# A change to a kernel

A Trainium2 kernel in raw Bass. Each change is traced through the code before it is run; then its result is given, and at the end why.

## The inputs

The reference program's inputs, by name, type and shape:

~~~text
x: float32 [4, 512, 512]
ctx_1024: float32 [4, 512, 256]
fside_BxSx2_0: float32 [4, 512, 2]
L0_xattn_Wq: float32 [128, 256]
L0_xattn_bq: float32 [128]
L0_xattn_Wk: float32 [128, 256]
L0_xattn_bk: float32 [128]
L0_ffn_gate_w: float32 [8, 512]
L0_ffn_gate_proj: float32 [8, 352, 512]
L0_ffn_up_proj: float32 [8, 352, 512]
L0_ffn_down_proj: float32 [8, 512, 352]
L1_xattn_Wq: float32 [512, 512]
L1_xattn_Wkv: float32 [256, 1024]
L1_xattn_Wout: float32 [512, 512]
L1_xattn_bout: float32 [512]
L1_ffn_Wg: float32 [1408, 512]
L1_ffn_Wu: float32 [1408, 512]
L1_ffn_Wd: float32 [512, 1408]
L1_ffn_Wr: float32 [8, 512]
L1_ffn_Ag: float32 [8, 16, 512]
L1_ffn_Bg: float32 [8, 1408, 16]
L1_ffn_Au: float32 [8, 16, 512]
L1_ffn_Bu: float32 [8, 1408, 16]
L1_ffn_Ad: float32 [8, 16, 1408]
L1_ffn_Bd: float32 [8, 512, 16]
~~~

## The kernel

This version passes the check below. Parts that the changes do not touch are left out, as marked.

~~~python
import numpy as np
import concourse.bass as bass
from concourse import mybir
FP32 = mybir.dt.float32
FP32R = mybir.dt.float32r
ALU = mybir.AluOpType
ACT = mybir.ActivationFunctionType
AXIS_X = mybir.AxisListType.X
P = 128
B, S, D = 4, 512, 512
TOKENS = B * S
TILES = TOKENS // P
TPB = S // P
DK = D // P
CTX = 256
CK = CTX // P
QK0 = 128
# ... lines 18 to 24 stand in the diff
ROPE_BASE = 10000.0
HI, LO = 0, 1
def ds(start, size):
    return bass.ds(start, size)
def fp32(ap):
    return ap.bitcast(FP32)
def product(nc, out, pairs):
    passes = [(l[a], r[b]) for l, r in pairs for a, b in ((HI, HI), (HI, LO), (LO, HI))]
    last = None
    for i, (l, r) in enumerate(passes):
        last = nc.tensor.matmul(out, l, r, start=(i == 0), stop=(i == len(passes) - 1))
    return last
def add_product(nc, out, l, r, start=False):
    last = None
    for i, (a, b) in enumerate(((HI, HI), (HI, LO), (LO, HI))):
        last = nc.tensor.matmul(out, l[a], r[b], start=(start and i == 0), stop=True, skip_group_check=True)
    return last
class TokenNorm:
    def __init__(self, nc, ctx, tag, stats):
        sb = lambda name, shape: ctx.enter_context(nc.sbuf_tensor(f"{tag}_{name}", shape, FP32))
        self.stats = stats
        self.moments = sb("moments", [P, TILES, 2])
        self.var, self.std, self.rstd = (sb(name, [P, TILES]) for name in ("var", "std", "rstd"))
        sem = lambda name: ctx.enter_context(nc.semaphore(f"{tag}_{name}"))
        self.var_ready = sem("var_ready")
        self.std_ready = sem("std_ready")
        self.xn_ready = sem("xn_ready")
# ... lines 52 to 59 left out
def token_rstd(nc, dve, n):
    dve.wait_ge(n.std_ready, 1)
    nc.vector.reciprocal(n.rstd[:], n.std[:])
    nc.vector.drain()
# ... lines 64 to 69 left out
class Split:
    def __init__(self, nc, ctx, tag):
        sem = lambda name: ctx.enter_context(nc.semaphore(f"{tag}_{name}"))
        self.filled = sem("filled")
        self.hi_done = sem("hi_done")
        self.split = sem("split")
# ... lines 76 to 81 left out
def transposes(nc, s, bank, ins, ident):
    last = None
    at = 0
    for a in ins:
        rows, cols = a.shape[0], a.shape[1]
        last = nc.tensor.transpose(bank[0:cols, at:at + rows], a, ident[0:rows, 0:rows])
        at += rows
    last.then_inc(s.filled, 1)
def phase_attention0(nc, io, x, ident, stats):
# ... lines 91 to 93 left out
    with ExitStack() as ctx:
        def sb(name, shape, dt=FP32):
# ... lines 96 to 103 stand in the diff
        wT = sb("wT", [P, 2, 2, CK, P], FP32R)
        ctx_raw = sb("ctx_raw", [P, TPB, CTX])
        ctxT = sb("ctxT", [P, 2, CK, S], FP32R)
        xnT = sb("xnT", [P, 2, DK, S], FP32R)
# ... lines 108 to 117 left out
        xn = sb("xn", [P, TPB, D])
# ... lines 119 to 123 left out
        w_in, x_in, ctx_in = sem("w_in"), sem("x_in"), sem("ctx_in")
# ... lines 125 to 130 left out
        FIRST_JOBS, JOBS = 1 + CK, 2 * TPB + CK
        block = ctx.enter_context(nc.Block())
# ... lines 133 to 137 left out
        def _(pool):
            nc.gpsimd.memset(ident[:], 0.0).then_inc(ident_ready, 1)
            pool.wait_ge(ident_ready, 1)
            nc.gpsimd.affine_select(out=ident[:], in_=ident[:], compare_op=ALU.not_equal, fill=1.0, base=0,
                                    pattern=[[-1, P]], channel_multiplier=1).then_inc(ident_ready, 1)
# ... lines 143 to 347 left out
    for source, top, hot in ((logits, t.top1, t.hot1), (t.rest, t.top2, t.hot2)):
# ... lines 349 to 362 left out
class TopTwo:
    def __init__(self, nc, ctx, tag, tiles, experts):
        def sb(name, shape):
            return ctx.enter_context(nc.sbuf_tensor(f"{tag}_{name}", shape, FP32))
        self.score, self.rest, self.hot1, self.hot2 = (
            sb(name, [P, tiles, experts]) for name in ("score", "rest", "hot1", "hot2"))
        self.top1, self.top2, self.best, self.gap, self.e, self.w1, self.w2, self.den = (
            sb(name, [P, tiles]) for name in ("top1", "top2", "best", "gap", "e", "w1", "w2", "den"))
# ... lines 371 to 381 stand in the diff
        def ps(name, shape):
            return ctx.enter_context(nc.psum_tensor(f"m_{name}", shape, FP32))
        def sem(name):
            return ctx.enter_context(nc.semaphore(f"m_{name}"))
        xnT = sb("xnT", [P, 2, DK, TOKENS], FP32R)
        gw_raw = sb("gw_raw", [E0, D])
        gwT = sb("gwT", [P, 2, DK, E0], FP32R)
        rl = sb("rl", [P, S])
# ... lines 390 to 406 stand in the diff
        y_ps = [ps(f"y{i}", [P, D]) for i in range(3)]
        prep_ps = ps("prep", [P, D])
# ... lines 409 to 415 stand in the diff
        gate_ready, up_ready, silu_done, hid_done, hid_hi, hid_split = (
            sem("gate_ready"), sem("up_ready"), sem("silu_done"), sem("hid_done"), sem("hid_hi"), sem("hid_split"))
# ... lines 418 to 450 stand in the diff
                pe.wait_ge(prep_.split, job)
                transposes(nc, prep_, prep_ps, prep_views(j, part)[0], ident)
# ... lines 453 to 475 left out
            with pe.Fori(1, NB) as b:
# ... lines 477 to 480 left out
                tile(b, TPB - 1)
# ... lines 482 to 526 stand in the diff
                _, psum, (hi, lo) = prep_views(j, part, bank)
                split_hi(nc, act, prep_, job, hi, psum)
# ... lines 529 to 539 left out
            with act.Fori(1, NB) as b:
                for k in range(TPB - 1):
                    tile(b, k)
# ... lines 543 to 569 stand in the diff
                _, psum, (hi, lo) = prep_views(j, part, bank)
                split_lo(nc, dve, prep_, job, lo, psum, hi)
# ... lines 572 to 595 left out
            with dve.Fori(1, NB - 1) as b:
                tiles(b)
# ... lines 598 to 606 stand in the diff
            nc.vector.tensor_tensor(t.gap[:], t.top2[:], t.top1[:], ALU.subtract).then_inc(gap_ready, 1)
# ... lines 608 to 612 left out
            nc.vector.tensor_tensor(t.w2[:], t.e[:], t.w1[:], ALU.mult)
            nc.vector.drain()
            wide = lambda a: a[:].unsqueeze(2).to_broadcast([P, TILES, E0])
# ... lines 616 to 667 stand in the diff
PAD = 32
def scratch(nc):
    def dram(name, shape, dt):
        return nc.dram_tensor(name, shape, dt, kind="Internal").ap()
# ... lines 672 to 676 left out
class OddBatch:
    def __init__(self, nc, ctx):
        self.qkT = [ctx.enter_context(nc.sbuf_tensor(f"q_qkT{i}1", [P, 2, QK_TILES, S], FP32R)) for i in range(2)]
        self.stored = ctx.enter_context(nc.semaphore("q_odd_stored"))
def store_qk(sp, scr, qkT, batch, stored, which=range(STORES)):
    for j in which:
        i, block_row, ht = j // (3 * QK_TILES), j // QK_TILES % 3, j % QK_TILES
        part = ((HI, HI, LO), (HI, LO, HI))[i][block_row]
        to = scr["qk"[i]][ds(batch * HEADS, HEADS), block_row * HD:(block_row + 1) * HD, :]
        sp.dma_start(to[ht * (P // HD):(ht + 1) * (P // HD)], fp32(qkT[i][:, part, ht, :])).then_inc(stored, DMA)
def phase_qkv1(nc, io, x, ident, stats, odd):
# ... lines 688 to 700 left out
    with ExitStack() as ctx:
        def sb(name, shape, dt=FP32):
            return ctx.enter_context(nc.sbuf_tensor(f"q_{name}", shape, dt))
        def ps(name, shape):
            return ctx.enter_context(nc.psum_tensor(f"q_{name}", shape, FP32))
        def sem(name):
            return ctx.enter_context(nc.semaphore(f"q_{name}"))
        wq_raw = sb("wq_raw", [P, DK, D])
        wkv_raw = sb("wkv_raw", [P, CK, 2 * D])
        wq = sb("wq", [P, 2, DK, D], FP32R)
        wkv = sb("wkv", [P, 2, CK, 2 * D], FP32R)
        pos = sb("pos", [P, TILES, AX])
# ... lines 713 to 716 left out
        xn = [sb(f"xn{i}", [P, D]) for i in range(2)]
        xnT = [sb(f"xnT{i}", [P, 2, DK, P], FP32R) for i in range(2)]
# ... lines 719 to 723 left out
        vpad = [sb(f"vpad{i}", [P, HEADS, PAD]) for i in range(2)]
        zeros = sb("zeros", [P, 2, S])
        n = TokenNorm(nc, ctx, "qn", stats)
        in_ps = [ps("xnt", [P, D]), ps("ctxt", [P, S])]
        turn_ps = [ps(f"turn{i}", [P, S]) for i in range(2)]
# ... lines 729 to 736 stand in the diff
        out_q = [sem("out_q0"), odd.stored]
        out_v = [sem(f"out_v{i}") for i in range(2)]
        PAIR = 2 * TPB
# ... lines 740 to 748 stand in the diff
            store(0, 0)
            with sp.Fori(1, B // 2) as pair:
                store(pair - 1, 1)
# ... lines 752 to 757 left out
        def _(pe):
            with pe.Fori(0, B // 2) as pair:
# ... lines 760 to 770 left out
                def turn(t):
                    for i in range(2):
                        job = 2 * (pair * PAIR + t) + i
                        pe.wait_ge(rot_done, job + 1)
                        pe.wait_ge(turn_.split, job)
# ... lines 776 to 782 stand in the diff
                        inputs(t + 1)
                    pe.wait_ge(in_.split, 2 * tile + 3)
# ... lines 785 to 790 stand in the diff
                    product(nc, v_ps[t % 2][:], [([ctxT[t % 2][:, h, k, :] for h in (HI, LO)],
                                                  [wkv[:, h, k, D:2 * D] for h in (HI, LO)]) for k in range(CK)]).then_inc(v_ready, 1)
                    if t:
                        turn(t - 1)
# ... lines 795 to 807 stand in the diff
                act.dma_start(ctx_raw[:], ctx_dram[:, ds(pair * PAIR, PAIR), :]).then_inc(ctx_in, DMA)
                def inputs(t):
                    for i, to in enumerate((xnT, ctxT)):
# ... lines 811 to 821 left out
                for t in range(PAIR):
# ... lines 823 to 826 left out
                    act.wait_ge(out_v[t % 2], (pair * (PAIR // 2) + t // 2) * DMA)
                    nc.scalar.activation(vpad[t % 2][:, :, 0:HD], v_ps[t % 2][:].rearrange("p (h c) -> p h c", h=HEADS),
# ... lines 829 to 834 stand in the diff
            for i in range(2):
                nc.gpsimd.memset(vpad[i][:], 0.0).then_inc(pads_set, 1)
            nc.gpsimd.memset(zeros[:], 0.0).then_inc(pads_set, 1)
            pool.wait_ge(pads_set, 3)
# ... lines 839 to 844 stand in the diff
                    for i in range(2):
                        pool.wait_ge(rope_done, 2 * tile + i + 1)
# ... lines 847 to 862 stand in the diff
                nc.vector.tensor_scalar(ang4[:, :, :, j], pos[:], FREQS[j], None, ALU.mult)
            nc.vector.drain()
            nc.vector.tensor_scalar(turns[:], ang[:], float(1.0 / TWO_PI), ROUND, ALU.mult, ALU.add)
# ... lines 866 to 868 left out
            source = ang
            for part in (c1, c2, c3):
                nc.vector.scalar_tensor_tensor(out=red[:], in0=turns[:], scalar=-part, in1=source[:], op0=ALU.mult, op1=ALU.add)
                nc.vector.drain()
                source = red
# ... lines 874 to 878 left out
            nc.vector.drain()
            nc.vector.tensor_scalar(mag[:], mag[:], -1.0, float(np.pi / 2), ALU.mult, ALU.add).then_inc(red_ready, 1)
            dve.wait_ge(trig_ready, 2)
# ... lines 882 to 891 stand in the diff
                        blocks = (DK, CK)[i]
                        split_lo(nc, dve, in_, 2 * (pair * PAIR + t) + i, to[t % 2][:, LO],
# ... lines 894 to 902 left out
                for t in range(PAIR):
# ... lines 904 to 917 left out
                    if t + 2 < PAIR:
                        dve.wait_ge(in_.filled, 2 * tile + 1)
                        normalise_tile(nc, n, x, tile + 2, xn[t % 2][:])
                    if t:
# ... lines 922 to 928 stand in the diff
    SCALE = 1.0 / float(np.sqrt(HD))
    with ExitStack() as ctx:
        def sb(name, shape, dt=FP32):
            return ctx.enter_context(nc.sbuf_tensor(f"r_{name}", shape, dt))
        def ps(name, shape):
            return ctx.enter_context(nc.psum_tensor(f"r_{name}", shape, FP32))
        def sem(name):
            return ctx.enter_context(nc.semaphore(f"r_{name}"))
# ... lines 937 to 949 left out
        PLACES = KT * GROUP + 2
        SHIFT_PLACE, OUT_PLACE = GROUP, 2 * GROUP + 1
# ... lines 952 to 965 left out
        block = ctx.enter_context(nc.Block())
# ... lines 967 to 987 left out
        def _(pool):
            set_slot(nc.gpsimd.memset, 0, (1,), lambda done: pool.wait_ge(slot_set_pool, done))
            for s in range(1, RING):
                set_slot(nc.gpsimd.memset, s, (0, 1), lambda done: pool.wait_ge(slot_set[s], done))
            pool.wait_ge(bout_in, DMA)
            with pool.Fori(0, TILES) as tile:
                nc.gpsimd.tensor_tensor(x[:, ds(tile, 1), :], x[:, ds(tile, 1), :],
                                        bout[:].rearrange("p (a c) -> p a c", a=1), ALU.add)
        @block.sync
        def _(sp):
# ... lines 998 to 1006 left out
            def shifts(g, s):
                sp.wait_ge(shift_copied, g + 1)
                for h in range(GROUP):
                    row = 64 * (h % 2) + 3 * HD
                    sp.dma_start(fp32(qS[s][row:row + 2, h // 2, :]), fp32(shiftT[s % 2][2 * h:2 * h + 2, :])).then_inc(shift_in[s], DMA)
            sp.wait_ge(slot_set[0], CONST_ROWS // 2)
            sp.wait_ge(slot_set_pool, CONST_ROWS // 2)
# ... lines 1014 to 1019 stand in the diff
            load(2, 2)
# ... lines 1021 to 1145 left out
        def _(dve):
# ... lines 1147 to 1170 left out
            def step(g, i, s, first, left):
# ... lines 1172 to 1175 left out
                        normalise(g - 1)
                if left >= 2:
# ... lines 1178 to 1184 stand in the diff
            return ctx.enter_context(nc.sbuf_tensor(f"o_{name}", shape, dt))
        def ps(name, shape):
# ... lines 1187 to 1205 stand in the diff
                pe.wait_ge(t_.split, tile + 2)
                pe.wait_ge(y_added, tile)
                product(nc, y_ps[t % 2][:], [([aT[t % 2][:, h, k, :] for h in (HI, LO)],
                                              [w[:, h, k, :] for h in (HI, LO)]) for k in range(DK)]).then_inc(y_ready, 1)
            with pe.Fori(0, B) as b:
                for t in range(TPB):
                    tile = b * TPB + t
                    pe.wait_ge(rows_ready, tile + 1)
# ... lines 1214 to 1227 stand in the diff
                    act.wait_ge(t_.filled, tile - 1 if t else b * TPB)
                    nc.scalar.activation(rows[t % 2][:].rearrange("p (g c) -> p g c", g=HEADS // GROUP),
                                         attn[:, ds(b * (HEADS // GROUP), HEADS // GROUP), t * GROUP:(t + 1) * GROUP, :]
                                         .rearrange("p g a c -> p g (a c)"), ACT.Copy).then_inc(rows_ready, 1)
                    split_hi(nc, act, t_, tile, aT[t % 2][:, HI], tp[t % 2][:].rearrange("p (k c) -> p k c", k=DK))
        @block.vector
# ... lines 1234 to 1241 stand in the diff
                                        x[:, ds(tile, 1), :], ALU.add).then_inc(y_added, 1)
# ... lines 1243 to 1256 left out
def phase_rope1(nc, io, x, ident, stats):
    from contextlib import ExitStack
    with ExitStack() as ctx:
# ... lines 1260 to 1267 stand in the diff
    NF = DFF // P
    HALVES = 2
    CH = B // HALVES
    HT, HTOK = CH * TPB, CH * S
    STEPS = NF * CH
    PREP = 4
    USES = TPB + 2
    gate_dram, up_dram, down_dram = io["L1_ffn_Wg"], io["L1_ffn_Wu"], io["L1_ffn_Wd"]
    out_dram = io["out"].rearrange("b (t p) d -> p (b t) d", p=P)
    with ExitStack() as ctx:
        def sb(name, shape, dt=FP32):
            return ctx.enter_context(nc.sbuf_tensor(f"f_{name}", shape, dt))
        def ps(name, shape):
            return ctx.enter_context(nc.psum_tensor(f"f_{name}", shape, FP32))
        def sem(name):
            return ctx.enter_context(nc.semaphore(f"f_{name}"))
        xnT = sb("xnT", [P, 2, DK, HTOK], FP32R)
# ... lines 1285 to 1288 left out
        gate_raw, up_raw, down_raw = sb("gate_raw", [P, D]), sb("up_raw", [P, D]), sb("down_raw", [P, DK, P])
        lora_raw = sb("lora_raw", [P, 3, P])
        gateT = [sb(f"gateT{s}", [P, 2, DK, P], FP32R) for s in range(2)]
        upT = [sb(f"upT{s}", [P, 2, DK, P], FP32R) for s in range(2)]
        downT = [sb(f"downT{s}", [P, 2, D], FP32R) for s in range(2)]
# ... lines 1294 to 1301 left out
        hidS = [sb(f"hidS{c}", [P, 3, 2, S], FP32R) for c in range(2)]
# ... lines 1303 to 1307 left out
        xn = work[:, 0:4, :]
        n = TokenNorm(nc, ctx, "fn", stats)
        t = TopTwo(nc, ctx, "ft", HT, E1)
        g_ps = [ps(f"g{c}", [P, S]) for c in range(CH)]
        u_ps = [ps(f"u{c}", [P, S]) for c in range(CH)]
        prep_ps = ps("prep", [P, S])
        y_ps = [ps(f"y{i}", [P, S]) for i in range(3)]
        c_, xt_, prep_ = Split(nc, ctx, "fc"), Split(nc, ctx, "fx"), Split(nc, ctx, "fp")
        am_ = Split(nc, ctx, "fa")
        const_in, raw_in = sem("const_in"), sem("raw_in")
        router_ready, router_copied, logits_ready, logits_done = (
            sem("router_ready"), sem("router_copied"), sem("logits_ready"), sem("logits_done"))
# ... lines 1320 to 1323 left out
        silu_done, hid_done, hid_hi, hid_split = sem("silu_done"), sem("hid_done"), sem("hid_hi"), sem("hid_split")
        y_ready, y_added = sem("y_ready"), sem("y_added")
# ... lines 1326 to 1330 left out
        block = ctx.enter_context(nc.Block())
        def first_bank(job):
            return (prep_ps, y_ps[2])[job % 2]
# ... lines 1334 to 1343 left out
        def prep_views(s, part, bank=prep_ps):
# ... lines 1345 to 1389 left out
            def prep(h, f, s, part):
                job = (h * NF + f) * PREP + part
                if part == 0:
                    pe.wait_ge(raw_in, (h * NF + f + 1) * LOADS * DMA)
                pe.wait_ge(prep_.split, job)
                transposes(nc, prep_, prep_ps, prep_views(s, part)[0], ident)
# ... lines 1396 to 1453 left out
                def down(step, s, c):
                    pe.wait_ge(hid_split, 3 * step + 3 + 1)
                    for i in range(TPB):
                        ring_wait(step, i)
                        product(nc, ring(c, i)[:], [([hidS[c][:, 0, j, i * P:(i + 1) * P] for j in (HI, LO)],
                                                     [downT[s][:, j, :] for j in (HI, LO)])]).then_inc(y_ready, 1)
# ... lines 1460 to 1511 left out
            def prep(h, f, s, part, bank=prep_ps):
                _, psum, (hi, lo) = prep_views(s, part, bank)
                split_hi(nc, act, prep_, (h * NF + f) * PREP + part, hi, psum)
# ... lines 1515 to 1593 left out
            def prep(h, f, s, part, bank=prep_ps):
                _, psum, (hi, lo) = prep_views(s, part, bank)
                split_lo(nc, dve, prep_, (h * NF + f) * PREP + part, lo, psum, hi)
# ... lines 1597 to 1740 left out
    arrays, io = {}, {}
# ... lines 1742 to 1744 left out
        io[name] = nc.dram_tensor(f"in_{name}", a.shape, _mybir.dt.from_np(a.dtype), kind="ExternalInput").ap()
# ... lines 1746 to 1750 left out
~~~

## The check

Each version is built for the chip and then run in the instruction-level simulator with its race detector on. The run must end, and the outputs must be finite and agree with the reference within bounds. A version can fail by a data race, a semaphore race, a deadlock, NaN or inf, wrong values, a read of memory that it has not written, or a refusal by the build. The simulator fills memory that was never written with NaN and refuses most reads of bytes that still belong to an earlier tile.

## Change 1, to the kernel above

~~~diff
--- before.py
+++ after.py
@@ -18,7 +18,6 @@
 EPS = 1e-5
 DMA = 16
 E0, F0 = 8, 352
-FW0 = [128, 128, 96]
 E1, R1, DFF = 8, 16, 1408
 SCALING1 = 2.0
 HEADS, HD = 32, 16
@@ -96,8 +95,11 @@
             return ctx.enter_context(nc.sbuf_tensor(f"a0_{name}", shape, dt))
         def ps(name, shape):
             return ctx.enter_context(nc.psum_tensor(f"a0_{name}", shape, FP32))
+        own_sems = []
         def sem(name):
-            return ctx.enter_context(nc.semaphore(f"a0_{name}"))
+            own_sems.append(nc.alloc_semaphore(name=f"a0_{name}"))
+            return own_sems[-1]
+        ctx.callback(lambda: nc.clear_and_free_semaphores(own_sems))
         wq_raw = sb("wq_raw", [P, CTX])
         wk_raw = sb("wk_raw", [P, CTX])
         bias = sb("bias", [P, 2])
@@ -371,11 +373,34 @@
 def phase_moe0(nc, io, x, ident, stats):
     from contextlib import ExitStack
     gate_dram, up_dram, down_dram = io["L0_ffn_gate_proj"], io["L0_ffn_up_proj"], io["L0_ffn_down_proj"]
-    NF = len(FW0)
     NB = B
-    STEPS = NF * NB
+    GROUP_E = 4
+    GROUP_TILES = GROUP_E * F0 // P
+    GROUPS_E = E0 // GROUP_E
+    HIDDEN_TILES = GROUPS_E * GROUP_TILES
+    GROUP_STEPS = GROUP_TILES * NB
+    SLOTS = 3
     PREP = 3
-    JOBS = NF * PREP
+    def slot(pos):
+        return pos % GROUP_TILES % SLOTS
+    def pieces(pos):
+        out, row = [], pos * P
+        while row < (pos + 1) * P:
+            e, f = row // F0, row % F0
+            rows = min(F0 - f, (pos + 1) * P - row)
+            out.append((e, f, row - pos * P, rows))
+            row += rows
+        return out
+    def loaded(group, pos, per_tile):
+        group, pos = group + pos // GROUP_TILES, pos % GROUP_TILES
+        same = [p for p in range(GROUP_TILES) if slot(p) == slot(pos)]
+        return (group * sum(per_tile(p) for p in same) + sum(per_tile(p) for p in same if p <= pos)) * DMA
+    def raw_loads(pos):
+        return 2 + len(pieces(pos))
+    def weight_loads(pos):
+        return len(pieces(pos))
+    gate_rows, up_rows = (d.rearrange("e f d -> (e f) d") for d in (gate_dram, up_dram))
+    weights_dram = nc.dram_tensor("expert_weights", [TILES, E0, P], FP32, kind="Internal").ap()
     with ExitStack() as ctx:
         def sb(name, shape, dt=FP32):
             return ctx.enter_context(nc.sbuf_tensor(f"m_{name}", shape, dt))
@@ -390,17 +415,19 @@
         logits = sb("logits", [P, TILES, E0])
         rev = sb("rev", [P, TILES, E0])
         weight = sb("weight", [P, TILES, E0])
-        gate_raw = [sb(f"gate_raw{j}", [P, D]) for j in range(NF)]
-        up_raw = [sb(f"up_raw{j}", [P, D]) for j in range(NF)]
-        down_raw = [sb(f"down_raw{j}", [P, DK, P]) for j in range(NF)]
-        gateT = [sb(f"gateT{j}", [P, 2, DK, P], FP32R) for j in range(NF)]
-        upT = [sb(f"upT{j}", [P, 2, DK, P], FP32R) for j in range(NF)]
-        downT = [sb(f"downT{j}", [P, 2, D], FP32R) for j in range(NF)]
+        weightT = sb("weightT", [TILES * E0, P])
+        gate_raw = [sb(f"gate_raw{j}", [P, D]) for j in range(SLOTS)]
+        up_raw = [sb(f"up_raw{j}", [P, D]) for j in range(SLOTS)]
+        down_raw = [sb(f"down_raw{j}", [P, DK, P]) for j in range(SLOTS)]
+        gateT = [sb(f"gateT{j}", [P, 2, DK, P], FP32R) for j in range(SLOTS)]
+        upT = [sb(f"upT{j}", [P, 2, DK, P], FP32R) for j in range(SLOTS)]
+        downT = [sb(f"downT{j}", [P, 2, D], FP32R) for j in range(SLOTS)]
+        row_weight = [sb(f"row_weight{j}", [P, TILES, P]) for j in range(SLOTS)]
         silu = [sb(f"silu{i}", [P, S]) for i in range(2)]
         hid = [sb(f"hid{i}", [P, S]) for i in range(2)]
         hidS = [sb(f"hidS{i}", [P, 2, S], FP32R) for i in range(2)]
         n = TokenNorm(nc, ctx, "mn", stats)
-        xn = sb("xn", [P, TPB, D])
+        xn = row_weight[SLOTS - 1][:].rearrange("p (t a) c -> p t (a c)", t=TPB)
         t = TopTwo(nc, ctx, "mt", TILES, E0)
         g_ps = [ps(f"g{i}", [P, S]) for i in range(2)]
         u_ps = [ps(f"u{i}", [P, S]) for i in range(2)]
@@ -409,7 +436,10 @@
         prep_ = Split(nc, ctx, "mp")
         xt_ = Split(nc, ctx, "mx")
         gw_in = sem("gw_in")
-        raw_in = [sem(f"raw_in{j}") for j in range(NF)]
+        raw_in = [sem(f"raw_in{j}") for j in range(SLOTS)]
+        weights_in = [sem(f"weights_in{j}") for j in range(SLOTS)]
+        weight_made, weight_turned, weight_copied, weight_stored, weighted = (
+            sem("weight_made"), sem("weight_turned"), sem("weight_copied"), sem("weight_stored"), sem("weighted"))
         router_ready, router_copied, logits_ready, logits_done = (
             sem("router_ready"), sem("router_copied"), sem("logits_ready"), sem("logits_done"))
         gap_ready, gap_exp, rl_clear = sem("gap_ready"), sem("gap_exp"), sem("rl_clear")
@@ -418,33 +448,50 @@
         y_ready, y_added = sem("y_ready"), sem("y_added")
         block = ctx.enter_context(nc.Block())
         def prep_views(j, part, bank=prep_ps):
-            f = FW0[j]
             if part < 2:
                 raw, to = ((gate_raw, gateT), (up_raw, upT))[part]
-                return ([raw[j][0:f, k * P:(k + 1) * P] for k in range(DK)],
-                        bank[:, 0:DK * f].rearrange("p (k c) -> p k c", k=DK),
-                        [to[j][:, h, :, 0:f] for h in (HI, LO)])
-            return ([down_raw[j][:, k, 0:f] for k in range(DK)], bank[0:f, :],
-                    [downT[j][0:f, h, :] for h in (HI, LO)])
+                return ([raw[j][:, k * P:(k + 1) * P] for k in range(DK)],
+                        bank[:].rearrange("p (k c) -> p k c", k=DK), [to[j][:, h] for h in (HI, LO)])
+            return [down_raw[j][:, k, :] for k in range(DK)], bank[:], [downT[j][:, h] for h in (HI, LO)]
         def first_bank(job):
             return (prep_ps, u_ps[0])[job % 2]
-        def prep_job(e, j, c):
-            return 2 * PREP + e * JOBS + j * PREP + c, (j + 2) % NF
         @block.sync
         def _(sp):
-            def load(e, j):
-                f0, f = sum(FW0[:j]), FW0[j]
-                sp.dma_start(gate_raw[j][0:f, :], gate_dram[ds(e, 1), f0:f0 + f, :].rearrange("e f d -> (e f) d")).then_inc(raw_in[j], DMA)
-                sp.dma_start(up_raw[j][0:f, :], up_dram[ds(e, 1), f0:f0 + f, :].rearrange("e f d -> (e f) d")).then_inc(raw_in[j], DMA)
-                sp.dma_start(down_raw[j][:, :, 0:f], down_dram[ds(e, 1), :, f0:f0 + f]
-                             .rearrange("e (k p) f -> p (e k) f", p=P)).then_inc(raw_in[j], DMA)
+            def load_raw(source, pos):
+                j, pos = slot(pos), pos % GROUP_TILES
+                rows = ds(source * (GROUP_TILES * P) + pos * P, P)
+                sp.dma_start(gate_raw[j][:], gate_rows[rows, :]).then_inc(raw_in[j], DMA)
+                sp.dma_start(up_raw[j][:], up_rows[rows, :]).then_inc(raw_in[j], DMA)
+                for e, f, row, n_rows in pieces(pos):
+                    sp.dma_start(down_raw[j][:, :, row:row + n_rows],
+                                 down_dram[ds(source * GROUP_E + e, 1), :, f:f + n_rows]
+                                 .rearrange("e (k p) f -> p (e k) f", p=P)).then_inc(raw_in[j], DMA)
+            def load_weights(source, pos):
+                j, pos = slot(pos), pos % GROUP_TILES
+                for e, f, row, n_rows in pieces(pos):
+                    sp.dma_start(row_weight[j][row:row + n_rows],
+                                 weights_dram[:, ds(source * GROUP_E + e, 1), :].rearrange("t e p -> e t p")
+                                 .to_broadcast([n_rows, TILES, P])).then_inc(weights_in[j], DMA)
             sp.dma_start(gw_raw[:], io["L0_ffn_gate_w"]).then_inc(gw_in, DMA)
-            for j in range(NF):
-                load(0, j)
-            with sp.Fori(1, E0) as e:
-                for j in range(NF):
-                    sp.wait_ge(prep_.filled, (e - 1) * JOBS + (j + 1) * PREP)
-                    load(e, j)
+            load_raw(0, 0)
+            load_raw(0, 1)
+            sp.wait_ge(weight_copied, 1)
+            sp.dma_start(weights_dram.rearrange("t e p -> (t e) p"), weightT[:]).then_inc(weight_stored, DMA)
+            sp.wait_ge(weight_stored, DMA)
+            load_weights(0, 0)
+            with sp.Fori(0, GROUPS_E) as g:
+                for pos in range(GROUP_TILES):
+                    tile = g * GROUP_TILES + pos
+                    source = lambda ahead: g if pos + ahead < GROUP_TILES else g * -1 + (GROUPS_E - 1)
+                    sp.wait_ge(prep_.filled, (tile + 1) * PREP)
+                    load_raw(source(2), pos + 2)
+                    sp.wait_ge(weighted, tile * NB)
+                    load_weights(source(1), pos + 1)
+            for j in range(SLOTS):
+                last = max(q for q in range(HIDDEN_TILES + 2) if slot(q) == j)
+                sp.wait_ge(raw_in[j], loaded(0, last, raw_loads))
+                last = max(q for q in range(HIDDEN_TILES + 1) if slot(q) == j)
+                sp.wait_ge(weights_in[j], loaded(0, last, weight_loads))
         @block.tensor
         def _(pe):
             def prep(job, j, part):
@@ -482,45 +529,43 @@
                 turn_logits(b - 1)
             for k in range(DK):
                 router(NB - 1, k)
-            for j in range(2):
-                pe.wait_ge(raw_in[j], 3 * DMA)
-                for part in range(PREP):
-                    job = j * PREP + part
-                    if job >= 2:
-                        pe.wait_ge(prep_.split, job - 1)
-                    transposes(nc, prep_, first_bank(job), prep_views(j, part)[0], ident)
             turn_logits(NB - 1)
-            pe.wait_ge(logits_done, NB)
-            def down(step, j, c):
+            pe.wait_ge(raw_in[0], loaded(0, 0, raw_loads))
+            for part in range(PREP):
+                if part >= 2:
+                    pe.wait_ge(prep_.split, part - 1)
+                transposes(nc, prep_, first_bank(part), prep_views(0, part)[0], ident)
+            pe.wait_ge(weight_made, 1)
+            nc.tensor.transpose(g_ps[1][:, 0:P], weight[:].rearrange("p t e -> p (t e)"), ident[:]).then_inc(weight_turned, 1)
+            pe.wait_ge(weight_copied, 1)
+            def down(g, local):
+                step = g * GROUP_STEPS + local
+                j, c = slot(local // NB), local % NB
                 pe.wait_ge(hid_split, step + 1)
-                f = FW0[j]
                 for i in range(TPB):
-                    pe.wait_ge(y_added, step * TPB + i)
-                    at = ((j * NB + c) * TPB + i) % 3
-                    product(nc, y_ps[at][:], [([hidS[c % 2][0:f, h, i * P:(i + 1) * P] for h in (HI, LO)],
-                                               [downT[j][0:f, h, :] for h in (HI, LO)])]).then_inc(y_ready, 1)
-            def expert(e, last):
-                for j in range(NF):
-                    f = FW0[j]
-                    pe.wait_ge(prep_.split, e * JOBS + (j + 1) * PREP)
+                    pe.wait_ge(y_added, step * TPB + i + (1 if local == 0 and i < 2 else 0))
+                    product(nc, y_ps[(local * TPB + i) % 3][:],
+                            [([hidS[c % 2][:, h, i * P:(i + 1) * P] for h in (HI, LO)],
+                              [downT[j][:, h, :] for h in (HI, LO)])]).then_inc(y_ready, 1)
+            with pe.Fori(0, GROUPS_E) as g:
+                for pos in range(GROUP_TILES):
+                    j = slot(pos)
+                    tile = g * GROUP_TILES + pos
+                    pe.wait_ge(prep_.split, (tile + 1) * PREP)
                     for c in range(NB):
-                        step = e * STEPS + j * NB + c
-                        pe.wait_ge(hid_done, step)
+                        local = pos * NB + c
+                        pe.wait_ge(hid_done, g * GROUP_STEPS + local)
                         for to, w, ready in ((g_ps, gateT, gate_ready), (u_ps, upT, up_ready)):
-                            product(nc, to[c % 2][0:f, :], [([w[j][:, h, k, 0:f] for h in (HI, LO)],
-                                                            [xnT[:, h, k, c * S:(c + 1) * S] for h in (HI, LO)])
-                                                           for k in range(DK)]).then_inc(ready, 1)
-                        if (j, c) != (0, 0):
-                            down(step - 1, *((j, c - 1) if c else (j - 1, NB - 1)))
-                        if c < PREP and not (last and j > 0):
-                            job, slot = prep_job(e, j, c)
+                            product(nc, to[c % 2][:], [([w[j][:, h, k, :] for h in (HI, LO)],
+                                                        [xnT[:, h, k, c * S:(c + 1) * S] for h in (HI, LO)])
+                                                       for k in range(DK)]).then_inc(ready, 1)
+                        if local:
+                            down(g, local - 1)
+                        if c < PREP:
                             if c == 0:
-                                pe.wait_ge(raw_in[slot], (e + 1 + (j > 0)) * 3 * DMA)
-                            prep(job, slot, c)
-                down(e * STEPS + STEPS - 1, NF - 1, NB - 1)
-            with pe.Fori(0, E0 - 1) as e:
-                expert(e, False)
-            expert(E0 - 1, True)
+                                pe.wait_ge(raw_in[slot(pos + 1)], loaded(g, pos + 1, raw_loads))
+                            prep((tile + 1) * PREP + c, slot(pos + 1), c)
+                down(g, GROUP_STEPS - 1)
         @block.scalar
         def _(act):
             def prep(job, j, part, bank=prep_ps):
@@ -543,27 +588,37 @@
                 copy_router(b - 1)
                 tile(b, TPB - 1)
             copy_router(NB - 1)
-            for j in range(2):
-                for part in range(PREP):
-                    prep(j * PREP + part, j, part, first_bank(j * PREP + part))
+            for part in range(2):
+                prep(part, 0, part, first_bank(part))
             act.wait_ge(gap_ready, 1)
             nc.scalar.activation(t.e[:], t.gap[:], ACT.Exp).then_inc(gap_exp, 1)
-            def expert(e, last):
-                for j in range(NF):
-                    f = FW0[j]
+            prep(2, 0, 2, first_bank(2))
+            act.wait_ge(weight_turned, 1)
+            nc.scalar.activation(weightT[:], g_ps[1][:, 0:P], ACT.Copy).then_inc(weight_copied, 1)
+            with act.Fori(0, GROUPS_E) as g:
+                for pos in range(GROUP_TILES):
+                    tile = g * GROUP_TILES + pos
                     for c in range(NB):
-                        step = e * STEPS + j * NB + c
+                        step = tile * NB + c
                         act.wait_ge(gate_ready, step + 1)
                         act.wait_ge(hid_done, step)
-                        nc.scalar.activation(silu[c % 2][0:f, :], g_ps[c % 2][0:f, :], ACT.Silu).then_inc(silu_done, 1)
+                        nc.scalar.activation(silu[c % 2][:], g_ps[c % 2][:], ACT.Silu).then_inc(silu_done, 1)
                         act.wait_ge(hid_done, step + 2)
-                        nc.scalar.activation(hidS[c % 2][0:f, HI, :], hid[c % 2][0:f, :], ACT.Copy).then_inc(hid_hi, 1)
-                        if c < PREP and not (last and j > 0):
-                            job, slot = prep_job(e, j, c)
-                            prep(job, slot, c)
-            with act.Fori(0, E0 - 1) as e:
-                expert(e, False)
-            expert(E0 - 1, True)
+                        nc.scalar.activation(hidS[c % 2][:, HI, :], hid[c % 2][:], ACT.Copy).then_inc(hid_hi, 1)
+                        if c < PREP:
+                            prep((tile + 1) * PREP + c, slot(pos + 1), c)
+        @block.gpsimd
+        def _(pool):
+            with pool.Fori(0, GROUPS_E) as g:
+                for pos in range(GROUP_TILES):
+                    for c in range(NB):
+                        step = (g * GROUP_TILES + pos) * NB + c
+                        if c == 0:
+                            pool.wait_ge(weights_in[slot(pos)], loaded(g, pos, weight_loads))
+                        pool.wait_ge(silu_done, step + 1)
+                        nc.gpsimd.tensor_tensor(silu[c % 2][:], silu[c % 2][:],
+                                                row_weight[slot(pos)][:, c * TPB:(c + 1) * TPB, :].rearrange("p t c -> p (t c)"),
+                                                ALU.mult).then_inc(weighted, 1)
         @block.vector
         def _(dve):
             def prep(job, j, part, bank=prep_ps):
@@ -598,9 +653,6 @@
                 copy_logits(b - 1)
             tiles(NB - 1, last=True)
             copy_logits(NB - 2)
-            for j in range(2):
-                for part in range(PREP):
-                    prep(j * PREP + part, j, part, first_bank(j * PREP + part))
             copy_logits(NB - 1)
             nc.vector.drain()
             top_two(nc, dve, logits, rev, t)
@@ -616,52 +668,43 @@
             nc.vector.tensor_tensor(t.hot1[:], t.hot1[:], wide(t.w1), ALU.mult)
             nc.vector.tensor_tensor(t.hot2[:], t.hot2[:], wide(t.w2), ALU.mult)
             nc.vector.drain()
-            nc.vector.tensor_tensor(weight[:], t.hot1[:], t.hot2[:], ALU.add)
-            nc.vector.drain()
-            def add(e, step, j, c, i):
-                dve.wait_ge(y_ready, step * TPB + i + 1)
-                at = ((j * NB + c) * TPB + i) % 3
-                tile = c * TPB + i
-                nc.vector.scalar_tensor_tensor(
-                    out=x[:, tile, :], in0=y_ps[at][:], scalar=weight[:, tile, ds(e, 1)], in1=x[:, tile, :],
-                    op0=ALU.mult, op1=ALU.add).then_inc(y_added, 1)
+            nc.vector.tensor_tensor(weight[:], t.hot1[:], t.hot2[:], ALU.add).then_inc(weight_made, 1)
+            for part in range(PREP):
+                prep(part, 0, part, first_bank(part))
+            def add(g, local, i):
+                dve.wait_ge(y_ready, (g * GROUP_STEPS + local) * TPB + i + 1)
+                at = local % NB * TPB + i
+                nc.vector.tensor_tensor(x[:, at, :], y_ps[(local * TPB + i) % 3][:], x[:, at, :], ALU.add).then_inc(y_added, 1)
             def chunk_stats(c):
                 for i in range(TPB):
                     tile_stats(nc, stats, x, c * TPB + i)
-            def expert(e, last):
-                for j in range(NF):
-                    f = FW0[j]
+            with dve.Fori(0, GROUPS_E) as g:
+                for pos in range(GROUP_TILES):
+                    tile = g * GROUP_TILES + pos
                     for c in range(NB):
-                        step = e * STEPS + j * NB + c
-                        before = (step - 1, *((j, c - 1) if c else (j - 1, NB - 1)))
-                        first = (j, c) == (0, 0)
-                        dve.wait_ge(silu_done, step + 1)
+                        local = pos * NB + c
+                        step = g * GROUP_STEPS + local
+                        dve.wait_ge(weighted, step + 1)
                         dve.wait_ge(up_ready, step + 1)
-                        nc.vector.tensor_tensor(hid[c % 2][0:f, :], u_ps[c % 2][0:f, :], silu[c % 2][0:f, :],
-                                                ALU.mult).then_inc(hid_done, 1)
-                        if not first:
-                            add(e, *before, 0)
+                        nc.vector.tensor_tensor(hid[c % 2][:], u_ps[c % 2][:], silu[c % 2][:], ALU.mult).then_inc(hid_done, 1)
+                        if local:
+                            add(g, local - 1, 0)
                         dve.wait_ge(hid_hi, step + 1)
-                        nc.vector.tensor_tensor(hidS[c % 2][0:f, LO, :], hid[c % 2][0:f, :],
-                                                fp32(hidS[c % 2][0:f, HI, :]), ALU.subtract).then_inc(hid_split, 1)
-                        if not first:
+                        nc.vector.tensor_tensor(hidS[c % 2][:, LO, :], hid[c % 2][:], fp32(hidS[c % 2][:, HI, :]),
+                                                ALU.subtract).then_inc(hid_split, 1)
+                        if local:
                             for i in range(1, TPB):
-                                add(e, *before, i)
-                        if last and j == NF - 1 and c >= 2:
+                                add(g, local - 1, i)
+                        if pos == GROUP_TILES - 1 and c >= 2:
                             dve.wait_ge(y_added, (step - 1) * TPB + 2)
                             chunk_stats(c - 2)
-                        if c < PREP and not (last and j > 0):
-                            job, slot = prep_job(e, j, c)
-                            prep(job, slot, c)
+                        if c < PREP:
+                            prep((tile + 1) * PREP + c, slot(pos + 1), c)
                 for i in range(TPB):
-                    add(e, e * STEPS + STEPS - 1, NF - 1, NB - 1, i)
-                if last:
-                    dve.wait_ge(y_added, E0 * STEPS * TPB + 2)
-                    chunk_stats(NB - 2)
-                    chunk_stats(NB - 1)
-            with dve.Fori(0, E0 - 1) as e:
-                expert(e, False)
-            expert(E0 - 1, True)
+                    add(g, GROUP_STEPS - 1, i)
+                dve.wait_ge(y_added, (g + 1) * (GROUP_STEPS * TPB) + 2)
+                chunk_stats(NB - 2)
+                chunk_stats(NB - 1)
 GROUP = 4
 GROUPS = B * HEADS // GROUP
 QROWS, KROWS = 3 * HD + 2, 3 * HD
@@ -729,8 +772,9 @@
         qk_ps = [ps("qp", [P, D]), ps("kp", [P, D])]
         v_ps = [ps(f"vp{i}", [P, D]) for i in range(2)]
         in_, turn_ = Split(nc, ctx, "qi"), Split(nc, ctx, "qt")
-        w_in, pos_in, ctx_in = sem("w_in"), sem("pos_in"), sem("ctx_in")
-        w_hi, w_split, red_ready, trig_ready = sem("w_hi"), sem("w_split"), sem("red_ready"), sem("trig_ready")
+        wq_in, wkv_in, pos_in, ctx_in = sem("wq_in"), sem("wkv_in"), sem("pos_in"), sem("ctx_in")
+        wq_hi, wkv_hi, wq_split, wkv_split = sem("wq_hi"), sem("wkv_hi"), sem("wq_split"), sem("wkv_split")
+        red_ready, trig_ready = sem("red_ready"), sem("trig_ready")
         qk_ready, rope_done, rot_done, v_ready, v_copied = (
             sem("qk_ready"), sem("rope_done"), sem("rot_done"), sem("v_ready"), sem("v_copied"))
         pads_set, out_zero = sem("pads_set"), sem("out_zero")
@@ -740,9 +784,9 @@
         block = ctx.enter_context(nc.Block())
         @block.sync
         def _(sp):
-            sp.dma_start(wq_raw[:], io["L1_xattn_Wq"].rearrange("(k p) n -> p k n", p=P)).then_inc(w_in, DMA)
-            sp.dma_start(wkv_raw[:], io["L1_xattn_Wkv"].rearrange("(k p) n -> p k n", p=P)).then_inc(w_in, DMA)
             sp.dma_start(pos[:], pos_dram).then_inc(pos_in, DMA)
+            sp.dma_start(wq_raw[:], io["L1_xattn_Wq"].rearrange("(k p) n -> p k n", p=P)).then_inc(wq_in, DMA)
+            sp.dma_start(wkv_raw[:], io["L1_xattn_Wkv"].rearrange("(k p) n -> p k n", p=P)).then_inc(wkv_in, DMA)
             def store(pair, e):
                 sp.wait_ge(turn_.split, 2 * (pair * PAIR + (e + 1) * TPB) + 1)
                 store_qk(sp, scr, qkT[e], 2 * pair + e, out_q[e])
@@ -776,7 +820,7 @@
                         transposes(nc, turn_, turn_ps[i], [rot[i][:, k * P:(k + 1) * P] for k in range(HT)], ident)
                 pe.wait_ge(ctx_in, DMA * (pair + 1))
                 inputs(0)
-                pe.wait_ge(w_split, 2)
+                pe.wait_ge(wq_split, 1)
                 for t in range(PAIR):
                     tile = pair * PAIR + t
                     if t + 1 < PAIR:
@@ -785,6 +829,8 @@
                     pe.wait_ge(rope_done, 2 * tile)
                     product(nc, qk_ps[0][:], [([xnT[t % 2][:, h, k, :] for h in (HI, LO)],
                                                [wq[:, h, k, :] for h in (HI, LO)]) for k in range(DK)]).then_inc(qk_ready, 1)
+                    if t == 0:
+                        pe.wait_ge(wkv_split, 1)
                     product(nc, qk_ps[1][:], [([ctxT[t % 2][:, h, k, :] for h in (HI, LO)],
                                                [wkv[:, h, k, 0:D] for h in (HI, LO)]) for k in range(CK)]).then_inc(qk_ready, 1)
                     pe.wait_ge(v_copied, tile)
@@ -795,13 +841,14 @@
                 turn(PAIR - 1)
         @block.scalar
         def _(act):
-            act.wait_ge(w_in, 2 * DMA)
-            nc.scalar.activation(wq[:, HI], wq_raw[:], ACT.Copy).then_inc(w_hi, 1)
-            nc.scalar.activation(wkv[:, HI], wkv_raw[:], ACT.Copy).then_inc(w_hi, 1)
             token_std(nc, act, n)
             act.wait_ge(red_ready, 1)
             nc.scalar.activation(sine[:], red[:], ACT.Sin).then_inc(trig_ready, 1)
             nc.scalar.activation(cosine[:], mag[:], ACT.Sin).then_inc(trig_ready, 1)
+            act.wait_ge(wq_in, DMA)
+            nc.scalar.activation(wq[:, HI], wq_raw[:], ACT.Copy).then_inc(wq_hi, 1)
+            act.wait_ge(wkv_in, DMA)
+            nc.scalar.activation(wkv[:, HI], wkv_raw[:], ACT.Copy).then_inc(wkv_hi, 1)
             act.wait_ge(pads_set, 5)
             with act.Fori(0, B // 2) as pair:
                 act.wait_ge(in_.filled, 2 * PAIR * pair)
@@ -829,6 +876,11 @@
                                          ACT.Copy).then_inc(v_copied, 1)
                     if t:
                         turn(t - 1)
+                    act.wait_ge(v_copied, tile + 1)
+                    groups = HEADS // GROUP
+                    act.dma_start(scr["v"][ds((2 * pair + t // TPB) * groups, groups), t % TPB * P:(t % TPB + 1) * P, :]
+                                  .rearrange("g p c -> p g c"),
+                                  vpad[t % 2][:].rearrange("p (g h) c -> p g (h c)", h=GROUP)).then_inc(out_v[t % 2], DMA)
                 turn(PAIR - 1)
         @block.gpsimd
         def _(pool):
@@ -839,6 +891,8 @@
             for i in range(2):
                 nc.gpsimd.memset(vpad[i][:, :, HD:HD + 1], 1.0).then_inc(pads_set, 1)
             pool.dma_start(scr["q"][:, 3 * HD:QROWS, :], zeros[:]).then_inc(out_zero, DMA)
+            pool.wait_ge(wkv_hi, 1)
+            nc.gpsimd.tensor_tensor(wkv[:, LO], wkv_raw[:], fp32(wkv[:, HI]), ALU.subtract).then_inc(wkv_split, 1)
             with pool.Fori(0, B // 2) as pair:
                 for t in range(PAIR):
                     tile = pair * PAIR + t
@@ -847,16 +901,12 @@
                         pool.wait_ge(turn_.filled, 2 * (tile - 1) + i + 1 if t else 2 * tile)
                         nc.gpsimd.tensor_tensor(rot[i][:], by_cos[i][:].rearrange("p h c -> p (h c)"),
                                                 by_sin[i][:].rearrange("p h c -> p (h c)"), ALU.add).then_inc(rot_done, 1)
-                    pool.wait_ge(v_copied, tile + 1)
-                    groups = HEADS // GROUP
-                    pool.dma_start(scr["v"][ds((2 * pair + t // TPB) * groups, groups), t % TPB * P:(t % TPB + 1) * P, :]
-                                   .rearrange("g p c -> p g c"),
-                                   vpad[t % 2][:].rearrange("p (g h) c -> p g (h c)", h=GROUP)).then_inc(out_v[t % 2], DMA)
         @block.vector
         def _(dve):
             dve.sem_inc(in_.split, 1)
             dve.sem_inc(turn_.split, 1)
             token_var(nc, n)
+            token_rstd(nc, dve, n)
             dve.wait_ge(pos_in, DMA)
             ang4 = ang[:].rearrange("p t (a j) -> p t a j", a=AX)
             for j in range(HALF):
@@ -882,10 +932,8 @@
             nc.vector.tensor_scalar(nsine[:], sine[:], -1.0, None, ALU.mult)
             for r in range(2):
                 nc.vector.tensor_copy(cos2[:].rearrange("p t (f r) -> p t f r", r=2)[:, :, :, r], cosine[:])
-            for i, (w, raw) in enumerate(((wq, wq_raw), (wkv, wkv_raw))):
-                dve.wait_ge(w_hi, i + 1)
-                nc.vector.tensor_tensor(w[:, LO], raw[:], fp32(w[:, HI]), ALU.subtract).then_inc(w_split, 1)
-            token_rstd(nc, dve, n)
+            dve.wait_ge(wq_hi, 1)
+            nc.vector.tensor_tensor(wq[:, LO], wq_raw[:], fp32(wq[:, HI]), ALU.subtract).then_inc(wq_split, 1)
             with dve.Fori(0, B // 2) as pair:
                 def inputs(t):
                     for i, to in enumerate((xnT, ctxT)):
@@ -922,7 +970,7 @@
                         turn(t - 1)
                 turn(PAIR - 1)
 RING = 4
-def phase_rope_attention1(nc, io, x, ident, odd, attn):
+def phase_rope_attention1(nc, io, x, ident, odd, attn, wout):
     from contextlib import ExitStack
     scr = io["scratch"]
     KT = S // P
@@ -1014,6 +1062,7 @@
             load(0, 0)
             sp.wait_ge(slot_set[1], CONST_ROWS)
             load(1, 1)
+            sp.dma_start(wout.raw[:], io["L1_xattn_Wout"].rearrange("(k p) n -> p k n", p=P)).then_inc(wout.loaded, DMA)
             sp.dma_start(bout[:], io["L1_xattn_bout"].rearrange("(a n) -> a n", a=1).to_broadcast([P, D])).then_inc(bout_in, DMA)
             shifts(0, 0)
             sp.wait_ge(slot_set[2], CONST_ROWS)
@@ -1178,7 +1227,11 @@
                     make_shifts((s + 2) % RING)
             steps(dve, step)
             normalise(GROUPS - 1)
-def phase_out1(nc, io, x, ident, stats, attn):
+class OutWeights:
+    def __init__(self, nc, ctx):
+        self.raw = ctx.enter_context(nc.sbuf_tensor("wout_raw", [P, DK, D], FP32))
+        self.loaded = ctx.enter_context(nc.semaphore("wout_in"))
+def phase_out1(nc, io, x, ident, stats, attn, wout):
     from contextlib import ExitStack
     with ExitStack() as ctx:
         def sb(name, shape, dt=FP32):
@@ -1187,19 +1240,15 @@
             return ctx.enter_context(nc.psum_tensor(f"o_{name}", shape, FP32))
         def sem(name):
             return ctx.enter_context(nc.semaphore(f"o_{name}"))
-        w_raw = sb("w_raw", [P, DK, D])
         w = sb("w", [P, 2, DK, D], FP32R)
         rows = [sb(f"rows{i}", [P, D]) for i in range(2)]
         aT = [sb(f"aT{i}", [P, 2, DK, P], FP32R) for i in range(2)]
         tp = [ps(f"tp{i}", [P, D]) for i in range(2)]
         y_ps = [ps(f"y{i}", [P, D]) for i in range(2)]
         t_ = Split(nc, ctx, "ot")
-        w_in, w_hi, w_split, rows_ready, y_ready, y_added = (
-            sem("w_in"), sem("w_hi"), sem("w_split"), sem("rows_ready"), sem("y_ready"), sem("y_added"))
+        w_hi, w_split, rows_ready, y_ready, y_added = (
+            sem("w_hi"), sem("w_split"), sem("rows_ready"), sem("y_ready"), sem("y_added"))
         block = ctx.enter_context(nc.Block())
-        @block.sync
-        def _(sp):
-            sp.dma_start(w_raw[:], io["L1_xattn_Wout"].rearrange("(k p) n -> p k n", p=P)).then_inc(w_in, DMA)
         @block.tensor
         def _(pe):
             def out_product(tile, t):
@@ -1214,14 +1263,15 @@
                     pe.wait_ge(t_.split, tile)
                     transposes(nc, t_, tp[t % 2], [rows[t % 2][:, k * P:(k + 1) * P] for k in range(DK)], ident)
                     if t == 0:
-                        pe.wait_ge(w_split, 1)
+                        pe.wait_ge(w_split, DK)
                     if t:
                         out_product(tile - 1, t - 1)
                 out_product(b * TPB + TPB - 1, TPB - 1)
         @block.scalar
         def _(act):
-            act.wait_ge(w_in, DMA)
-            nc.scalar.activation(w[:, HI], w_raw[:], ACT.Copy).then_inc(w_hi, 1)
+            act.wait_ge(wout.loaded, DMA)
+            for k in range(DK):
+                nc.scalar.activation(w[:, HI, k, :], wout.raw[:, k, :], ACT.Copy).then_inc(w_hi, 1)
             with act.Fori(0, B) as b:
                 for t in range(TPB):
                     tile = b * TPB + t
@@ -1234,8 +1284,9 @@
         def _(dve):
             dve.sem_inc(t_.split, 1)
             dve.sem_inc(y_added, 1)
-            dve.wait_ge(w_hi, 1)
-            nc.vector.tensor_tensor(w[:, LO], w_raw[:], fp32(w[:, HI]), ALU.subtract).then_inc(w_split, 1)
+            for k in range(DK):
+                dve.wait_ge(w_hi, k + 1)
+                nc.vector.tensor_tensor(w[:, LO, k, :], wout.raw[:, k, :], fp32(w[:, HI, k, :]), ALU.subtract).then_inc(w_split, 1)
             def add(tile, t):
                 dve.wait_ge(y_ready, tile + 1)
                 nc.vector.tensor_tensor(x[:, ds(tile, 1), :], y_ps[t % 2][:].rearrange("p (a c) -> p a c", a=1),
@@ -1260,8 +1311,9 @@
         odd = OddBatch(nc, ctx)
         phase_qkv1(nc, io, x, ident, stats, odd)
         attn = ctx.enter_context(nc.sbuf_tensor("attn", [P, GROUPS, TPB * GROUP, HD], FP32))
-        phase_rope_attention1(nc, io, x, ident, odd, attn)
-        phase_out1(nc, io, x, ident, stats, attn)
+        wout = OutWeights(nc, ctx)
+        phase_rope_attention1(nc, io, x, ident, odd, attn, wout)
+        phase_out1(nc, io, x, ident, stats, attn, wout)
 def phase_ffn1(nc, io, x, ident, stats):
     from contextlib import ExitStack
     ER = E1 * R1
~~~

### Trace

Step 1. Hunks in order.
- `FW0` removed.
- attention0: `sem` uses `alloc_semaphore`, and a callback calls `clear_and_free_semaphores`.
- moe0 constants: 11 hidden tiles per group of 4 experts, 2 groups, 3 slots, helpers `slot`, `pieces`, `loaded`, and DRAM `expert_weights`.
- moe0 buffers: `weightT`, `row_weight`; `xn` becomes a view of `row_weight[2]`; new semaphores.
- moe0 SP, PE, ACT, a new Pool block, and DVE: loops over g and pos; the expert weight multiplies `silu` on Pool.
- qkv1: `w_in`, `w_hi`, `w_split` divided in two; ACT reordered; wkv LO moves to Pool; the v store moves to ACT; `token_rstd` moves earlier.
- rope_attention1 and out1: `wout.raw` is loaded one phase earlier, and the split goes per k.

Step 2. Semaphore clearing. `ctx.callback` is registered before the block is entered, so the block leaves first and the clear follows all attention0 work. Are the clears ordered before moe0's increments, if moe0 reuses the numbers? The printed lines show neither the allocator's order nor what the call emits. This stays open and is not a finding.

Step 3. Shapes. 4*352/128 = 11 exactly, so all 128 rows of each tile are real. `pieces(2)` covers rows 256..383: (0,256,0,96) and (1,0,96,32). `pieces(5)` splits 64/64 and `pieces(8)` 32/96. Each fills rows 0..127, so `down_raw` and `row_weight` are completely written. The DMA source `e (k p) f -> p (e k) f` is [128,4,n], matching its destination.

Step 4. Slots. Positions 0..10 map to 0,1,2,0,1,2,0,1,2,0,1; 11 maps to 0 and 12 to 1. The wrap shortens reuse to two tiles. Is `gateT[0]` of tile 9 still read when tile 11 is prepared at pos=10, c=0? PE issues `down(g, local - 1)`, the last use of tile 9, before `prep(...)`. The Trainium skill's TensorE page says matmuls complete in program order, so `filled` follows that use. At g=1, pos=0, `down(0, 43)` likewise precedes the prep into slot 1.

Step 5. Raw loads. At pos=9 SP waits filled >= 30, so tile 9 is transposed, then loads pos 11 into slot 0. At pos=10 it waits 33 and loads slot 1, last held by tile 10. At pos=0 it waits 3 (the prologue) and loads slot 2. PE waits `loaded(g, pos + 1, raw_loads)`; at pos=10 that is (g+1) full sums plus `raw_loads(0)`. The slot's earlier loads were all awaited before it was reused, so only the full total meets the wait. The tail loads 22 and 23 wrap to group 0 and stay in bounds, and SP waits for them at the end.

Step 6. Row weights. `weight` [128,(t e)] is transposed into `g_ps[1]`, giving partition t*8+e. ACT copies it, SP stores it as `(t e) p`, and waits `weight_stored` before reading. `row_weight[j][row,t,p]` is then the weight of that row's expert for token t*128+p, and columns c*4..c*4+3 match batch c. Overwrite: at pos=10 SP waits weighted >= 40 (g=0), so tile 9's reads of slot 0 are done. At tile 11 it waits 44, which frees slot 1. The `xn` view in slot 2 is first overwritten after weighted >= 4, long after the xn transposes that feed the router. Count and data both agree.

Step 7. Prologue deadlock question. PE issues jobs 0 and 1, then job 2 waits split >= 1. DVE splits job 0 only after `weight_made`, which needs `gap_exp`. ACT takes the hi parts of jobs 0 and 1, needing only `filled`, then does Exp, then job 2. DVE proceeds, PE issues job 2, then the weight transpose; ACT does prep 2 and the copy. There is no cycle. Job 2 reuses `prep_ps` after job 0 is split; `u_ps[0]` is written by the first up product only after split >= 3. The bank written by `turn_logits` is in lines left out.

Step 8. y banks. 176 uses per group, and 176 % 3 = 2, yet group 1 restarts at bank 0. Use 176 takes bank 0, last used by 174; it needs 175 adds. The waits of the old code and the final `+ 2` imply `y_added` starts at 2, so 177 is required: 176 + 0 + 1. Use 177 (bank 1, last 175) needs 178: 177 + 1. Use 178 takes bank 2, last 173, and its wait is ample. Use 179 needs add 176 done, 179. For g=0 the first waits are 1 and 2, both met by the start value. The extra 1 exactly covers the shift.

Step 9. The silu chain. ACT writes `silu`, Pool multiplies it after `silu_done`, DVE waits `weighted`, then `hid_done` lets ACT overwrite two steps later. Pool's operands are all SBUF. `hidS` HI at a step follows `hid` of that step, before which DVE added every product of step-2, so PE has read it; at the group end the adds of step 43 come before step 44. `tile_stats` run in group 0 too, but group 1 rewrites them after the final adds.

Step 10. moe0 space. x 32, xnT 64, raw 18, weights 36, row_weight 24, silu, hid and hidS 16, and about 10 for the rest, near 200 KiB against about 208. It fits.

Step 11. qkv1. The old `token_rstd` drain stood after `nsine` and `cos2`, and now it stands earlier. Are the tables read too soon? The wq LO instruction follows them on DVE and signals `wq_split`; PE waits that before the first `qk_ready`. A rope step that waits `qk_ready` is then behind them; its lines are left out. `rstd` itself is still drained. ACT waits `red_ready` before wq, DVE waits `trig_ready` before `wq_hi`, Pool waits `wkv_hi`, PE waits `wkv_split`: all forward, no cycle.

Step 12. v store. ACT waits `v_copied >= tile + 1` before its own DMA, and `out_v` before rewriting `vpad`, so one DMA per semaphore is in flight. The pads are covered by `pads_set` 5.

Step 13. wout. `loaded` is awaited by ACT, DVE follows `w_hi` k+1, and PE waits `w_split` 4. The buffer adds 8 KiB to the attention phase, whose total cannot be formed.

Step 14. Weighing. No printed line shows a certain fault. The open risks are the clear in step 2 (a semaphore race) and the moved drain in step 11. The riskiest new access is group 1's first down product into `y_ps[0]`, closed by `(1 if local == 0 and i < 2 else 0)`. The forecast is a pass.

Verdict before the run: it passes the check (chance of passing: 66 in 100).

### Result

The version failed with a semaphore race.

~~~text
SemaphoreRace: SP (I-915) increments semaphore 115:m_gw_in from 0 to 16 but is not ordered after Pool (I-911), which cleared it: on hardware the increment may land before that and be discarded.
~~~

## Trying a fix

The message says that the SP increment I-915 takes semaphore 115, `m_gw_in`, from 0 to 16, unordered after the Pool clear I-911; the clear can discard it. Step 2 left this question open. Change 1 allocates attention0's semaphores by `nc.alloc_semaphore` and clears them through `ctx.callback`, after the block has ended. The number is then likely reused by `m_gw_in`. In `phase_moe0`, SP issues `sp.dma_start(gw_raw[:], ...)` with no wait before it and nothing printed makes it follow Pool's clear. A repair must put the clear before every later user, whichever engine increments. Waiting only on SP would leave increments by other engines unordered. The scoped `nc.semaphore`, used by the passing version and all other phases, restores the ordered release for all. No other printed `sem` has this slip.

~~~diff
--- before.py
+++ after.py
@@ -96,9 +96,6 @@
         def ps(name, shape):
             return ctx.enter_context(nc.psum_tensor(f"a0_{name}", shape, FP32))
-        own_sems = []
         def sem(name):
-            own_sems.append(nc.alloc_semaphore(name=f"a0_{name}"))
-            return own_sems[-1]
-        ctx.callback(lambda: nc.clear_and_free_semaphores(own_sems))
+            return ctx.enter_context(nc.semaphore(f"a0_{name}"))
         wq_raw = sb("wq_raw", [P, CTX])
         wk_raw = sb("wk_raw", [P, CTX])
~~~

Attention0 again releases its semaphores exactly as in the passing version, so the clear without ordering that I-911 performed is gone. The count of semaphores and the space stay the same. The risk lies in what the first message hid: the regrouped expert loops, the bank of `turn_logits` in left-out lines, the final wait for the moved v store, and the drain moved before `nsine` and `cos2`. The printed counts hold, which favours a pass. Chance of passing: 77 in 100.

The patched version stopped with an error in the simulator.

~~~text
RuntimeError: Attempt to update semaphore #120 f_hid_split but uncleared and last updated by a0_ident_ready
~~~

### A second try, on top of the first

The first race is gone, but the first patch fell short. It removed the clear along with its missing order, so its cause was wrong in assuming that the scoped `nc.semaphore` clears on release. The new message says that #120 is updated as `f_hid_split`, uncleared and last updated by `a0_ident_ready`. Change 1 adds semaphores: eight more in moe0 (`weights_in` three, `weight_made` to `weighted` five) and three more in qkv1. Likely the unused numbers then run out by `phase_ffn1`, so attention0's numbers come back holding old counts. The clear of `own_sems` is therefore needed, and so is an order from that clear to every engine's later work. The callbacks of `ctx` run last registered first, so a barrier over all engines registered before the clear follows it.

~~~diff
--- before.py
+++ after.py
@@ -96,6 +96,10 @@
         def ps(name, shape):
             return ctx.enter_context(nc.psum_tensor(f"a0_{name}", shape, FP32))
+        own_sems = []
         def sem(name):
-            return ctx.enter_context(nc.semaphore(f"a0_{name}"))
+            own_sems.append(nc.alloc_semaphore(name=f"a0_{name}"))
+            return own_sems[-1]
+        ctx.callback(lambda: nc.all_engine_barrier())
+        ctx.callback(lambda: nc.clear_and_free_semaphores(own_sems))
         wq_raw = sb("wq_raw", [P, CTX])
         wk_raw = sb("wk_raw", [P, CTX])
~~~

The clear returns, so attention0's counts no longer reach a later phase. The barrier after it orders Pool's clear before the SP increment of `m_gw_in` and before all other engines' later updates. No space or count changes. The last run reached updates in the final phase without reporting a race in moe0 or qkv1, which favours a pass. What remains is whether the cleared numbers suffice for all later phases, and an unseen fault late in the run. Chance of passing: 82 in 100.

The patched version passed the check.

The patched version passed: with the clear restored and a barrier registered to run after it, neither message returned. It was not run on a chip. The patch cures the fault and keeps all of change 1. It may order more than the first message needed, since every engine waits for all the others at the end of attention0. That the unused numbers ran out by `phase_ffn1`, and that #120 came from there, is a guess at the allocator.

## Why change 1 failed

The deciding rule is the first message's: an increment of a semaphore must be ordered after a clear of it, or the clear may discard it. The second message adds another: a semaphore that still holds an earlier owner's count, uncleared, may not be updated under a new name. The clear alone breaks the first rule, and the scoped allocation alone broke the second once change 1 was in. The clear followed by the barrier meets both.

Before the change no clear of these numbers is printed, and the second message shows that the scoped release leaves a number uncleared, so that release has no clear to race with a later increment. The kernel passed, so no uncleared number was met under a new name either; likely there were still enough unused ones.

A chip would be exposed to the first fault too: the Trainium skill's overview says engines run in parallel and synchronize only through semaphores. A discarded increment would leave a wait for 16 on `gw_in` unmet; that outcome was not run.

The trace in hindsight. Step 2 reached the place and asked the right question, then left it open: "This stays open and is not a finding." It settled only one side, that the clear follows attention0's work. The other side needed the first semaphore increments of the next phase, and no barrier is printed between the callback and them. The name `clear_and_free_semaphores` says the numbers return for reuse. The call's engine and any barrier inside it are not printed, so the race could be judged likely, not certain.

Step 14 did list the clear as a possible semaphore race, yet gave the verdict to a pass and called the y bank access the riskiest. The only other risk it kept, the moved drain in step 11, is in neither message; the patched version keeps that code and passes. The y bank counts of step 8 recount correctly.

The first try asked what the clear broke, but not why the change had added it. The semaphores that change 1 adds in later phases were a hint that numbers could be reused.

To carry over. When a change clears and frees semaphores at the end of a phase, check both sides of the clear: the last waits before it, and the first increment of the next phase on every other engine, which must be ordered after the clear, by a barrier or by waits, if the number can be reused. Before taking such a clear out, check that no later phase reuses the numbers uncleared.
